# A change to a kernel

A Trainium2 kernel in raw Bass. Each change is traced through the code before it is run; then its result is given, and at the end why.

## The inputs

From the reference program:

~~~python
kernel_name = 'mk_prb_d4_jaxref_r8_d48a6e'
~~~

The reference program's inputs, by name, type and shape:

~~~text
L0_attn_x: float32 [4, 512, 128]
L0_attn_Wq: float32 [128, 128]
L0_attn_Wk: float32 [128, 128]
L0_attn_Wv: float32 [128, 128]
L0_attn_Wo: float32 [128, 128]
L0_attn_W_down_kv: float32 [128, 32]
L0_attn_W_up_k: float32 [32, 128]
L0_attn_W_up_v: float32 [32, 128]
L0_ffn_U1: float32 [128, 32]
L0_ffn_V1: float32 [32, 512]
L0_ffn_b1: float32 [512]
L0_ffn_U2: float32 [512, 32]
L0_ffn_V2: float32 [32, 128]
L0_ffn_b2: float32 [128]
L1_attn_u: float32 [128]
L1_attn_W: float32 [384, 128]
L1_attn_b: float32 [384]
L1_attn_gamma: float32 [128]
L1_attn_beta: float32 [128]
L1_ffn_w_gate: float32 [352, 128]
L1_ffn_w_up: float32 [352, 128]
L1_ffn_w_down: float32 [128, 352]
L2_attn_basis_q: float32 [32, 128]
L2_attn_phase_q: float32 [128, 32]
L2_attn_amp_q: float32 [128, 32]
L2_attn_basis_k: float32 [32, 128]
L2_attn_phase_k: float32 [128, 32]
L2_attn_amp_k: float32 [128, 32]
L2_attn_basis_v: float32 [32, 128]
L2_attn_phase_v: float32 [128, 32]
L2_attn_amp_v: float32 [128, 32]
L2_attn_basis_o: float32 [32, 128]
L2_attn_phase_o: float32 [128, 32]
L2_attn_amp_o: float32 [128, 32]
L2_ffn_router_w: float32 [128, 32]
L2_ffn_w_gate: float32 [32, 128, 96]
L2_ffn_w_up: float32 [32, 128, 96]
L2_ffn_w_down: float32 [32, 96, 128]
L2_ffn_sh_gate: float32 [128, 256]
L2_ffn_sh_up: float32 [128, 256]
L2_ffn_sh_down: float32 [256, 128]
L2_ffn_sh_gate_w: float32 [128, 1]
L3_attn_wq: float32 [128, 128]
L3_attn_bq: float32 [128]
L3_attn_wk: float32 [128, 128]
L3_attn_bk: float32 [128]
L3_attn_wv: float32 [128, 128]
L3_attn_bv: float32 [128]
L3_attn_wo: float32 [128, 128]
L3_attn_bo: float32 [128]
L3_attn_rot_cos: float32 [512, 4]
L3_attn_rot_sin: float32 [512, 4]
L3_ffn_Wg: float32 [128, 16]
L3_ffn_W1: float32 [16, 128, 256]
L3_ffn_b1: float32 [16, 256]
L3_ffn_W11: float32 [16, 128, 256]
L3_ffn_b11: float32 [16, 256]
L3_ffn_W2: float32 [16, 256, 128]
L3_ffn_b2: float32 [16, 128]
L3_ffn_Ws1: float32 [128, 512]
L3_ffn_bs1: float32 [512]
L3_ffn_Ws11: float32 [128, 512]
L3_ffn_bs11: float32 [512]
L3_ffn_Ws2: float32 [512, 128]
L3_ffn_bs2: float32 [128]
~~~

## The kernel

This version passes the check below. Parts that the changes do not touch are left out, as marked.

~~~python
import numpy as np
from contextlib import ExitStack
import concourse.bass as bass
from concourse import mybir
F32 = mybir.dt.float32
BF16 = mybir.dt.bfloat16
I32 = mybir.dt.int32
ALU = mybir.AluOpType
ACT = mybir.ActivationFunctionType
AX = mybir.AxisListType
NB, S, D = 4, 512, 128
NT = NB * S // 128
# ... lines 13 to 19 left out
        self.value, self.after = 0, {}
    def up(self, *event):
        self.value += self.by
        self.after[event] = self.value
        return self.sem, self.by
    def mark(self, *event):
        self.after[event] = self.value
# ... lines 27 to 29 left out
    def wait_ge(self, signal, *event):
        value = signal.after.get(event, 0) if self.dry else signal.after[event]
        if value > self.passed.get(signal, 0):
            self.passed[signal] = value
            self.e.wait_ge(signal.sem, value)
# ... lines 35 to 44 left out
def build(nc, ctx, T, out):
    def sb(name, shape, dt=F32):
        return ctx.enter_context(nc.sbuf_tensor(name, shape, dt))
    signals = []
    def signal(name, by=1):
        signals.append(Signal(ctx.enter_context(nc.semaphore(name)), by))
# ... lines 51 to 53 left out
    X = sb("X", [128, NT, D])
    XN = sb("XN", [128, NT, D])
    XT = sb("XT", [128, NB * S])
    YT = XN[:, :, :].rearrange("p n d -> p (n d)")
    RA = sb("RA", [128, 22528])
    RB = sb("RB", [128, 13824])
# ... lines 60 to 62 left out
    nmx = sb("nmx", [128, 3, 16])
# ... lines 64 to 93 left out
    bank = [PS[:, i, :] for i in range(8)]
# ... lines 95 to 158 left out
    IDX = RA[:, 8192:8256].bitcast(I32).rearrange("p (n j) -> p n j", j=4)
    WJ = RA[:, 8256:8320].rearrange("p (n j) -> p n j", j=4)
    TE = RA[0:1, 8320:8416].bitcast(I32)
    SG = RA[:, 8416:8432]
# ... lines 163 to 168 stand in the diff
    SELB = RA[0:54, 11136:12288].bitcast(BF16)
    B2 = W5[0:54, 2, 0:64].bitcast(BF16)
# ... lines 171 to 187 left out
    w3gu = RB[:, 0:9216].rearrange("p (e i) -> p e i", e=18)
    w3d = RB[:, 9216:13824].rearrange("p (c k) -> p c k", k=128)
# ... lines 190 to 198 left out
    W2S, W3S = loads("w2s"), loads("w3s")
# ... lines 200 to 206 left out
    GATH = [loads(f"gather{i}") for i in range(6)]
    STORE = loads("store")
    XT_P, SCORE, TURN, VALUE, MISC = (signal("pe_" + n) for n in ("xt", "score", "turn", "value", "misc"))
    FF_P, GATE_P, HID, XTURN, HTURN, DOWN = (signal("pe_" + n) for n in ("ff", "gate", "hid", "xturn", "hturn", "down"))
    LN, XT_V, CLIP, ROWMAX, MISC_V, PARTS_V, FIN, XW = (signal("dve_" + n) for n in ("ln", "xt", "clip", "rowmax", "misc", "parts", "fin", "x"))
    FF_V, GATE_V, SCAN, CARRY, ROUTE, GATED, YO_V, COMB = (signal("dve_" + n) for n in ("ff", "gate", "scan", "carry", "route", "gated", "yo", "comb"))
    SQ, XT_A, EXP, EVAC, MISC_A, FF_A, GATE_A, TANH, ROUTE_A = (signal("act_" + n) for n in ("sqrt", "xt", "exp", "evac", "misc", "ff", "gate", "tanh", "route"))
    STEP_H, XG_A, HT_A = signal("act_step"), signal("act_xg"), signal("act_ht")
    SET, PARTS_P, BIAS_P, NEGMAX = signal("pool_set"), signal("pool_parts"), signal("pool_bias"), signal("pool_negmax")
    TURN0 = 3
    VALUES0 = {(g, kt): 4 * g + 4 + TURN0 + min(kt, 2) if g < 15 else 67 for g in range(16) for kt in range(4)}
# ... lines 218 to 226 stand in the diff
            for i, name, half in ((0, "stats", 0), (1, "stats", 1), (2, "var", 0), (4, "scaled", 0), (5, "scaled", 1), (7, "features", 0)):
                todo.setdefault(q + i, []).append((name, b, half))
        q = READY3[0]
        for i in range(2):
            todo.setdefault(q + 8 + i, []).append(("prep", 0, i))
        for i in range(4):
            todo.setdefault(q + 11 + i, []).append(("split", i))
            todo.setdefault(q + 11 + i, []).append(("values", 0, i))
        return todo
    def beside(layer):
        lag = LAG
# ... lines 238 to 250 left out
        def slot(n, i, *task):
            todo.setdefault((n, i), []).append(task)
        for g in range(16):
# ... lines 254 to 256 left out
            slot(n, 3, "out4", g)
            slot(n + 1, 1, "divide", g)
            if g % 4 == 3:
                slot(n + 1, 3, "otok", g // 4)
                slot(n + 2, 2, "proj", g // 4)
                if layer == 2:
                    slot(n + 3, 0, "proj2", g // 4)
                slot(n + 3, 2, "add", g // 4)
        for b in range(1, 4):
            for i in range(3 if layer == 2 else 2):
                slot(16 * (b - 1) + 1 + i, 2, "prep", b, i)
            if layer == 2:
                slot(16 * (b - 1) + 13, 0, "values", b, 0)
            else:
                for i in range(4):
                    slot(16 * (b - 1) + lag + (0, 0, 1, 1)[i], (3, 3, 0, 0)[i], "values", b, i)
        return todo
    SIDE = {0: 7, 1: 7, 2: 2, 3: 2}
    def chunk(layer, k, j):
        return PC[:, (4 * k + j + 256 * (layer - 2)) % 12, :]
    def at(layer, k):
# ... lines 278 to 331 stand in the diff
    for i in range(6):
        for s_ in range(10):
# ... lines 334 to 374 left out
    def pe_program(pe):
        e = pe.e
        free = [[] for _ in range(8)]
        def claim(bk):
            for what, *event in free[bk]:
                pe.wait_ge(what, *event)
        def turned(bk, sources):
# ... lines 382 to 384 left out
        def mm(o, l, r, first=True, last=True):
            return e.matmul(o, l, r, start=first, stop=last)
        def to_features(layer, which=range(4)):
# ... lines 388 to 399 left out
        def early3(name, b, *more):
            if name == "features":
                features3(b)
            elif name == "prep":
                prep3(0, *more)
            elif name == "values" and more[0] == 0:
                prep3(0, 3)
            elif name == "w3":
                claim(2)
                pe.wait_ge(W3A, "all")
                turned(2, [W4[:, i, :] for i in range(4)]).then_inc(*MISC.up("w3"))
                free[2] = [(MISC_V, "w3")]
        def wait_xt(layer, b):
            pe.wait_ge(XT_A if b % 2 else XT_V, layer, b)
# ... lines 414 to 604 left out
        def attention0():
            for n in range(64 + 10):
                s, h, k = (n // 4) % 4, n % 4, n - TURN0
                for u in range(2):
# ... lines 609 to 615 left out
                    if 0 <= k < 64:
                        for kt in (2 * u, 2 * u + 1):
# ... lines 618 to 620 left out
                            turned(bk, [Y[k % 4][:, qt, 128 * kt:128 * kt + 128] for qt in range(4)]).then_inc(*TURN.up(k, kt))
# ... lines 622 to 624 left out
                if n == 65:
                    claim(0)
                    pe.wait_ge(W1, "all")
                    turned(0, [Wl1[:, c, :] for c in range(3)]).then_inc(*GATE_P.up("w"))
# ... lines 629 to 644 left out
        def ranks(lx, layer):
# ... lines 646 to 648 left out
            pe.wait_ge(ROUTE, "counts", lx)
# ... lines 650 to 655 left out
        rows = {}
        def expert_step(lx, task):
            name = task[0]
            nsh, G, f, XGT = len(shared[lx]), groups[lx], ffs[lx], XGTs[lx]
            if name == "hidden":
# ... lines 661 to 663 left out
                if i == 0:
                    pe.wait_ge((W2S, W3S)[lx], "all")
                    if lx:
                        pe.wait_ge(B3DN, "all")
                        pe.wait_ge(B2DN, "all")
# ... lines 669 to 677 stand in the diff
                    for g in range(G):
                        r = G * (i - nsh) + g
                        o = bank[bk][:, 2 * f * g:2 * f * g + 2 * f]
                        if not pe.dry:
                            ins = mm(o, XGT[:, i % 2, 128 * g:128 * g + 128], RB[:, bass.ds(rows[r][0], 2 * f)], True, lx == 0)
                            if lx:
                                ins = mm(o, SELB[:, bass.ds(rows[r][2], 128)], BI[:, :], False, True)
# ... lines 685 to 687 left out
                free[bk] = [(TANH, lx, i), (GATED, lx, i)]
            elif name == "turned":
                i = task[1]
                claim(2)
                pe.wait_ge(ROUTE, "te", lx)
                for g in range(G):
                    r = G * (i - nsh) + g
                    if not pe.dry:
                        v = nc.values_load(TE[0:1, r:r + 1], engines=[mybir.EngineType.PE], min_val=0, max_val=nexps[lx] - 1,
                                           skip_runtime_bounds_check_because="a count of experts, cut to the last one on the chip")
                        rows[r] = (e.snap(v * (2 * f)), e.snap(v * (128 * ((f + 127) // 128)) + dn0s[lx]), e.snap(v * 128) if lx else None)
                    pe.wait_ge(XGIN[r // 2 % 3], lx, r // 2)
                    ins = e.transpose(bank[2][:, 128 * g:128 * g + 128], XG[:, r // 2 % 3, r % 2, :], ident[:, :])
                ins.then_inc(*XTURN.up(lx, i))
# ... lines 702 to 708 stand in the diff
                pe.wait_ge(GATED, lx, i)
                for c in range(G * (f // m)):
                    ins = e.transpose(bank[bk][0:m, 128 * c:128 * c + 128], HB[:, i % 2, m * c:m * c + m], ident[:, :])
                ins.then_inc(*HTURN.up(lx, i))
# ... lines 713 to 726 stand in the diff
                        mm(o, SELB[:, 128 * be:128 * be + 128], B2, True, False)
                    elif lx and not pe.dry:
                        mm(o, SELB[:, bass.ds(rows[r][2], 128)], B2, True, False)
                    for c in range(nc_):
                        lhs = HT[0:m, i % 2, nc_ * g + c, :]
                        if i < nsh:
                            ins = mm(o, lhs, shared[lx][i][3][c], c == 0 and lx == 0, c == nc_ - 1)
                        elif pe.dry:
                            ins = e
# ... lines 736 to 747 stand in the diff
                free[bk] = [(ROWMAX, layer, n, i)]
            if 0 <= k < 64:
# ... lines 750 to 756 left out
                value(layer, k - 1)
            if at_ in LOGITS:
# ... lines 759 to 766 stand in the diff
        to_features(0, (0,))
        prep0_first()
# ... lines 769 to 773 left out
        def tokens1(b):
            claim(4 + b)
            pe.wait_ge(LN, "out2", 4 * b + 3)
            turned(4 + b, [XMs[b][:, j, :] for j in range(4)]).then_inc(*XT_P.up(1, b))
            free[4 + b] = [(XT_V, 1, b)]
        def gates1(b):
            for c in range(3):
# ... lines 781 to 783 left out
                mm(bank[c], WT1[:, c, :], XT[:, bs(b)]).then_inc(*GATE_P.up(b, c))
# ... lines 785 to 792 left out
        def feed1(task):
            name = task[0]
            if name == "wave_t":
                claim(6)
                pe.wait_ge(FF_V, "wave", 9)
                turned(6, [am[:, 0:96], am[:, 96:128], bas[0:96, 0, :], bas[0:32, 1, :]]).then_inc(*MISC.up("wT"))
                free[6] = [(MISC_A, "baT")]
            elif name == "wt":
# ... lines 801 to 803 left out
                if i < 2:
                    turned(0, [(wg_r, wu_r)[i][:, c, :] for c in range(3)]).then_inc(*FF_P.up("wt", i))
                else:
                    turned(0, [wd_r[:, 128 * c:128 * c + (128 if c < 2 else 96)] for c in range(3)]).then_inc(*FF_P.up("wt", i))
                free[0] = [(FF_A, "wt", i)]
            elif name == "xt":
# ... lines 810 to 812 left out
                turned(7, [xq[:, n, :], xq[:, n + 1, :]]).then_inc(*FF_P.up("xt", n))
                free[7] = [(FF_A, "xt", n)]
            elif name == "mm":
# ... lines 816 to 820 left out
                mm(bank[u][:, 0:352], xqT[:, 128 * (n % 4):128 * (n % 4) + 128], wgT).then_inc(*FF_P.up("gate", n))
# ... lines 822 to 824 left out
            elif name == "ht":
# ... lines 826 to 829 left out
                turned(4 + u, [hq[:, u, 128 * c:128 * c + (128 if c < 2 else 96)] for c in range(3)]).then_inc(*FF_P.up("ht", n))
# ... lines 831 to 840 left out
        for t in range(S):
            for task in between.get(t, ()):
                feed1(task)
        for b in range(4):
            back_to_x(1, b)
# ... lines 846 to 852 stand in the diff
        changes = [0]
        def norm(layer, source, target, ready):
# ... lines 855 to 862 left out
            e.tensor_scalar(sd[:, :], mv[:, :, 1], 1e-5, None, ALU.add).then_inc(*LN.up("var", layer))
# ... lines 864 to 868 left out
        def x_last(n):
            if n in written:
                dve.wait_ge(XW, *written[n])
        def to_features(layer, which=(0, 2)):
            for i in which:
                dve.wait_ge(XT_P, layer, i)
                e.tensor_copy(XT[:, 512 * i:512 * i + 512], bank[4 + i]).then_inc(*XT_V.up(layer, i))
        def values(layer, b, part=0):
# ... lines 877 to 910 left out
        def aside(layer, task):
# ... lines 912 to 917 left out
            elif name == "divide":
# ... lines 919 to 926 left out
                if hg == 0 and (layer == 3 or g >= 4):
                    last = group(layer, g - 1)
# ... lines 929 to 1010 left out
        def routing(lx, layer):
# ... lines 1012 to 1017 left out
            def up(*event):
                return ROUTE.up(*event)
# ... lines 1020 to 1025 left out
                e.tensor_copy(E[:, :, ne], L[:, :, ne]).then_inc(*up("gate"))
# ... lines 1027 to 1093 left out
            e.tensor_scalar(eqk, V8[:, :, 0:k], -1.0, None, ALU.add).then_inc(*up())
            yield
            dve.wait_last(ROUTE)
# ... lines 1097 to 1102 left out
            dve.wait_last(ROUTE)
            e.tensor_reduce(EQ[0:1, 0:ntile], cm, AX.X, ALU.add).then_inc(*up())
            yield
            dve.wait_last(ROUTE)
            e.tensor_scalar(EQ[0:1, 0:ntile], EQ[0:1, 0:ntile], float(ne - 1), None, ALU.min).then_inc(*up())
            yield
            dve.wait_last(ROUTE)
# ... lines 1110 to 1115 left out
            dve.wait_last(ROUTE)
            e.tensor_reduce(sd[:, :], ev, AX.X, ALU.add).then_inc(*up())
            yield
            dve.wait_last(ROUTE)
            e.reciprocal(rs[:, :], sd[:, :]).then_inc(*up())
            yield
            dve.wait_last(ROUTE)
# ... lines 1123 to 1125 left out
            for j in range(k):
                dve.wait_last(ROUTE)
                e.tensor_tensor(eq, vs, V8[:, :, j:j + 1].broadcast_to([128, 16, ne]), ALU.is_equal).then_inc(*up())
                yield
                dve.wait_last(ROUTE)
                e.tensor_tensor(eq, eq, ev, ALU.mult).then_inc(*up())
                yield
                dve.wait_last(ROUTE)
                e.tensor_reduce(WJ[:, :, j], eq, AX.X, ALU.add).then_inc(*up())
                yield
            if ncol > ne:
                dve.wait_ge(ROUTE_A, "gate")
                e.tensor_scalar(SG[:, :], E[:, :, ne], 0.25, 0.25, ALU.mult, ALU.add).then_inc(*up())
                yield
            dve.wait_last(ROUTE)
            e.tensor_scalar(WJ[:, :, 0:k], WJ[:, :, 0:k], 0.5, None, ALU.mult).then_inc(*up("done", lx))
            yield
        def expert_step(lx, task):
            name = task[0]
            nsh, G, f = len(shared[lx]), groups[lx], ffs[lx]
# ... lines 1146 to 1166 stand in the diff
                else:
                    if i - nsh >= 3:
                        dve.wait_ge(YOUT[i % 3], lx, i - 3)
                    e.tensor_copy(YOs[lx][:, i % 3, :], o[:, 0:128 * G]).then_inc(*YO_V.up(lx, i))
            elif name == "combine":
                i = task[1]
                n, j = i // topk[lx], i % topk[lx]
                dve.wait_ge(GATH[i % 6], lx, i)
                x_last(n)
                dve.wait_ge(ROUTE, "done", lx)
                e.scalar_tensor_tensor(out=X[:, n, :], in0=XG[:, i % 6 // 2, i % 2, :], scalar=WJ[:, n, j:j + 1], in1=X[:, n, :],
                                       op0=ALU.mult, op1=ALU.add).then_inc(*XW.up("routed", lx, i))
                written[n] = ("routed", lx, i)
        route = [routing(0, 2), routing(1, 3)]
        def step(layer, n, i):
            lx = layer - 2
            if n < 64:
                g, c = n // 4, 4 * (n % 4) + i
# ... lines 1185 to 1197 stand in the diff
        def rope(dst, src, np_, *event):
            s4 = src.rearrange("p (g j r) -> p g j r", j=4, r=2)
# ... lines 1200 to 1213 left out
            e.tensor_tensor(d4[:, :, :, 1], d4[:, :, :, 1], t4, ALU.add).then_inc(*MISC_V.up(*event))
        def early3(name, b, *more):
            tiles = range(4 * b, 4 * b + 4)
            t = slice(4 * b, 4 * b + 4)
            if name == "w3":
                dve.wait_ge(MISC, "w3")
                e.tensor_copy(w3t, bank[2][:, 0:256]).then_inc(*MISC_V.up())
                e.tensor_copy(wT[:, 256:512], bank[2][:, 256:512]).then_inc(*MISC_V.up("w3"))
            elif name == "rope":
                dve.wait_ge(W3A, "all")
                if b == 0:
                    rope(wT[:, 0:256], w3t, 128)
                else:
                    rope(br3, brow[:, 0:256], 1, "rope")
            elif name == "stats":
                for n in tiles[2 * more[0]:2 * more[0] + 2]:
                    x_last(n)
                    e.bn_stats(st[:, n, :], X[:, n, :]).then_inc(*LN.up())
            elif name == "var":
                dve.wait_last(LN)
                for n in tiles:
                    e.bn_aggr(mv[:, n, :], st[:, n, :]).then_inc(*LN.up())
                dve.wait_last(LN)
                e.tensor_scalar(sd[:, t], mv[:, t, 1], 1e-5, None, ALU.add).then_inc(*LN.up("var", 3, b))
            elif name == "scaled":
                dve.wait_ge(SQ, 3, b)
                dve.wait_ge(SCAT, 0, "all")
                if more[0] == 0:
                    e.reciprocal(rs[:, t], sd[:, t]).then_inc(*LN.up())
                    dve.wait_last(LN)
                for n in tiles[2 * more[0]:2 * more[0] + 2]:
                    scaled(n, X, XN, "out", 3, n)
            elif name == "features":
                if b % 2 == 0:
                    dve.wait_ge(XT_P, 3, b)
                    e.tensor_copy(XT[:, bs(b)], bank[FEATURES3[b]]).then_inc(*XT_V.up(3, b))
            elif name == "split":
                split(3, b)
            elif name == "values":
                values(3, 0, *more)
# ... lines 1254 to 1295 left out
        e.tensor_copy(low[:, 2, :], bank[5][0:32, :]).then_inc(*FF_V.up("down", 0))
# ... lines 1297 to 1313 left out
        last = tokens1(range(12, 16))
# ... lines 1315 to 1378 left out
        def feed1(task):
# ... lines 1380 to 1393 left out
            elif name == "h":
                n, s = task[1:]
                u = n % 2
                if s == 0:
                    dve.wait_ge(FF_A, "tanh", n)
                    e.scalar_tensor_tensor(out=hs[:, u, :], in0=hs[:, u, :], scalar=1.0, in1=bank[u][:, 0:352],
                                           op0=ALU.add, op1=ALU.mult).then_inc(*FF_V.up("h", n, 0))
# ... lines 1401 to 1412 left out
        for t in range(S):
            sc = SC[:, t % 2, :]
            dve.wait_ge(TANH, t)
            dve.wait_last(CARRY)
            e.tensor_tensor_scan(sc, RA[:, 16 * t:16 * t + 16], RA[:, 8192 + 16 * t:8192 + 16 * t + 16], 0.0, ALU.mult, ALU.subtract).then_inc(*SCAN.up(t))
# ... lines 1418 to 1429 left out
        norm(2, X, XN, lambda: dve.wait_last(XW))
        dve.wait_last(FF_V)
        for n in range(NT):
            scaled(n, X, XN, "out", 2, n)
        to_features(2)
# ... lines 1435 to 1441 stand in the diff
        def root(layer):
            act.wait_ge(LN, "var", layer)
            e.sqrt(sd[:, :], sd[:, :]).then_inc(*SQ.up(layer))
        def to_features(layer):
            for i in (1, 3):
                act.wait_ge(XT_P, layer, i)
                e.copy(XT[:, 512 * i:512 * i + 512], bank[4 + i]).then_inc(*XT_A.up(layer, i))
# ... lines 1449 to 1480 left out
        def prep3(b, i):
# ... lines 1482 to 1486 left out
            else:
                act.wait_ge(MISC, "v", 3, b)
                part = i - 3
# ... lines 1490 to 1539 left out
        def attention0():
            for n in range(64 + 10):
# ... lines 1542 to 1562 left out
                for task in side[0].get(n, ()):
                    aside(0, task)
        def expert_step(lx, task):
            name = task[0]
            nsh, G, f = len(shared[lx]), groups[lx], ffs[lx]
# ... lines 1568 to 1579 stand in the diff
                if i - nsh >= 2:
                    act.wait_ge(HID, lx, i - 2)
# ... lines 1582 to 1588 stand in the diff
                if i >= 2:
                    act.wait_ge(DOWN, lx, i - 2)
                e.copy(HT[0:m, i % 2, 0:c, :], bank[3 + i % 2][0:m, 0:128 * c].rearrange("p (c k) -> p c k", k=128)).then_inc(*HT_A.up(lx, i))
        def step(layer, n, i):
            lx, k, at_ = layer - 2, n - LAG, 4 * n + i - ROUTE_LATE[layer]
            if 0 <= k < 64:
                if i == 0 and (k >= 3 or lx):
                    last = at(layer, k - 3)
                    act.wait_ge(VALUE, last[0], last[1] // 4, last[1] % 4)
                act.wait_ge(SCORE, layer, "w", k, i)
                e.activation(chunk(layer, k, i), bank[(1, 5)[i % 2]], ACT.Exp).then_inc(*EXP.up(layer, k, i))
            if at_ == GATE_AT and lx == 0:
                act.wait_ge(ROUTE, "gate")
                e.activation(E[:, :, 32], E[:, :, 32], ACT.Tanh, scale=0.5).then_inc(*ROUTE_A.up("gate"))
# ... lines 1603 to 1610 stand in the diff
        def early3(name, b, *more):
            if name == "var":
                act.wait_ge(LN, "var", 3, b)
                t = slice(4 * b, 4 * b + 4)
                e.sqrt(sd[:, t], sd[:, t]).then_inc(*SQ.up(3, b))
            elif name == "features":
                if b % 2:
                    act.wait_ge(XT_P, 3, b)
                    e.copy(XT[:, bs(b)], bank[FEATURES3[b]]).then_inc(*XT_A.up(3, b))
            elif name == "prep":
                prep3(0, *more)
            elif name == "values":
                prep3(0, 3 + more[0])
        L = LG[:, 0:16 * 40].rearrange("p (n e) -> p n e", n=16)
        E = LG[:, 640:640 + 16 * 36].rearrange("p (n e) -> p n e", n=16)
        def feed0_beside(b, i):
# ... lines 1627 to 1632 left out
            elif i < 5:
                c = i - 1
                act.wait_ge(FF_P, "hid", b, c)
                act.wait_ge(FF_P, "down", b - 1)
                e.activation(Hb[:, c, :], bank[7], ACT.Identity, bias=b1c[:, c:c + 1]).then_inc(*FF_A.up("raw", b, c))
            elif i == 6:
                act.wait_ge(FF_P, "down", b)
                act.wait_ge(FF_P, "out", b - 1)
                e.copy(low[:, 2, :], bank[7][0:32, :]).then_inc(*FF_A.up("down", b))
# ... lines 1642 to 1670 left out
        def feed1(task):
            name = task[0]
            if name == "sin":
                act.wait_ge(FF_V, "wave", 5)
                e.activation(nn, rr, ACT.Sin, scale=0.5).then_inc(*MISC_A.up("sin"))
# ... lines 1676 to 1695 left out
            elif name == "tanh":
                n = task[1]
                act.wait_ge(FF_P, "gate", n)
                if n >= 2:
                    act.wait_ge(FF_V, "h", n - 2, 11)
                e.activation(hs[:, n % 2, :], bank[n % 2][:, 0:352], ACT.Tanh, scale=0.5).then_inc(*FF_A.up("tanh", n))
# ... lines 1702 to 1714 left out
        e.activation(D1[:, 0, :, 1:3], a0[:, :].unsqueeze(2).broadcast_to([128, 4, 2]), ACT.Tanh).then_inc(*TANH.up(0))
        for t in range(S):
            if t + 1 < S:
                act.wait_ge(SCAN, t)
                sv = SC[:, t % 2, :].rearrange("p (b e) -> p b e", e=4)
                e.activation(D1[:, t + 1, :, 1:3], sv[:, :, 3:4].broadcast_to([128, 4, 2]), ACT.Tanh).then_inc(*TANH.up(t + 1))
            for task in between.get(t, ()):
                feed1(task)
        FF_A.mark("end1")
        root(2)
# ... lines 1725 to 1731 stand in the diff
            if i == 0:
                pool.wait_ge(MISC_A, "k", layer, b)
# ... lines 1734 to 1743 left out
        def expert_step(lx, task):
            name, k = task[0], topk[lx]
            if name == "gather":
                i = task[1]
                n, j = i // k, i % k
                if i == 0:
                    for u in range(3):
                        pool.wait_ge(YOUT[u], lx, "all")
                        pool.wait_ge(XGIN[u], lx, "all")
                    pool.wait_ge(XTURN, lx, items[lx] - 1)
                if i >= 6:
                    pool.wait_ge(XW, "routed", lx, i - 6)
                e.indirect_dma_start(XG[:, i % 6 // 2, i % 2, :], None, yd[lx],
                                     bass.IndirectOffsetOnAxis(ap=IDX[:, n, j:j + 1], axis=0)).then_inc(*GATH[i % 6].up(lx, i))
        def scatter(lx, i):
            if i == 0:
                pool.wait_ge(ROUTE, "index", lx)
# ... lines 1761 to 1764 left out
        def biases():
            pool.wait_ge(SEL, "all")
            e.tensor_copy(SELB[:, :], SLt[:, :]).then_inc(*BIAS_P.up("sel"))
# ... lines 1768 to 1776 left out
            e.tensor_tensor(BFu, BFu, BFu, ALU.add).then_inc(*BIAS_P.up())
# ... lines 1778 to 1784 left out
            e.tensor_tensor(BPu[:, 2, :], BFu, BPu[:, 1, :], ALU.subtract).then_inc(*BIAS_P.up("all"))
        def step(layer, n, i):
            at_ = 4 * n + i - ROUTE_LATE[layer] - SCATTER_FROM
            if at_ >= 0:
# ... lines 1789 to 1796 stand in the diff
            if n % 16 in (3, 4, 5, 6) and n < 48:
                part_of(layer, n // 16 + 1, n % 16 - 3)
# ... lines 1799 to 1823 left out
        e.memset(D1[:, 0, :, 0], 0.0).then_inc(*SET.up())
        e.memset(D1[:, 511:513, :, 3], 0.0).then_inc(*SET.up("ones1"))
# ... lines 1826 to 1832 stand in the diff
            if layer or b:
                sp.wait_ge(PARTS_P if b else PARTS_V, layer, b)
            d = scr[layer, b]
            if layer == 0 and b == 0:
                for w in range(2):
                    sp.wait_ge(PARTS_V, *((0, 0) if w else ("q", 0)))
# ... lines 1839 to 1848 left out
        def stack(layer, g):
            b, u = g // 4, g % 4
            sp.wait_ge(SPLIT_OUT[b % 2], layer, b)
            if layer == 0 and g >= 4:
                sp.wait_ge(SCORE, 0, 4 * g - 13, 1)
            elif layer == 3 or g >= 4:
                last = at(layer, 4 * g - 13)
                sp.wait_ge(SCORE, last[0], "w", last[1], 3)
# ... lines 1857 to 1861 left out
            if layer == 2 and b == 0:
                sp.wait_ge(ONES, "all")
# ... lines 1864 to 1870 left out
        def step(layer, n, i):
            lx = layer - 2
            if i == 0:
# ... lines 1874 to 1879 left out
                    split_out(3, n // 16 + 1, range(4 * q, 4 * q + 4))
                if layer == 2 and n == 1:
# ... lines 1882 to 1890 stand in the diff
                split_out(3, 0, range(2 * q, 2 * q + 2))
                if q == 7:
                    stack(3, 0)
        def weights(lx, i):
            if i < 0:
                return
            if i == 0:
                sp.wait_ge(ROUTE, "done", lx)
                if lx == 0:
                    sp.wait_ge(BIAS_P, "all")
                    sp.wait_ge(B2UP, "all")
                    sp.wait_ge(B3UP, "all")
            if lx == 0:
                if i < 2:
                    e.dma_start(s2gu[:, 256 * i:256 * i + 256], T["L2_ffn_" + ("sh_gate", "sh_up")[i]]).then_inc(*W2S.up())
                elif i == 2:
                    e.dma_start(s2d, T["L2_ffn_sh_down"].rearrange("(c p) h -> p c h", p=128)).then_inc(*W2S.up("all"))
                elif i < 19:
                    c, w = (i - 3) // 2, (i - 3) % 2
                    e.dma_start(w2gu[:, 4 * c:4 * c + 4, 96 * w:96 * w + 96],
                                T["L2_ffn_" + ("w_gate", "w_up")[w]][4 * c:4 * c + 4, :, :].rearrange("e h i -> h e i")).then_inc(*W2.up())
                elif i < 23:
# ... lines 1913 to 1930 stand in the diff
            for i, n in enumerate("qkv"):
                e.dma_start(brow[:, 128 * i:128 * i + 128], T["L3_attn_b" + n].rearrange("(p c) -> p c", p=1)).then_inc(*W3A.up())
# ... lines 1933 to 1942 left out
        def bias_parts():
            sp.wait_ge(BIAS_P, "b3")
            e.dma_start(d_b3.rearrange("c e k -> e c k"), BPt[:, :, :]).then_inc(*B3UP.up("all"))
            sp.wait_ge(BIAS_P, "all")
            e.dma_start(d_b2.rearrange("c e k -> e c k"), BPu).then_inc(*B2UP.up("all"))
            sp.wait_ge(B3UP, "all")
            e.dma_start(BI, d_b3.rearrange("c e k -> (c e) k")).then_inc(*B3DN.up("all"))
            sp.wait_ge(B2UP, "all")
            e.dma_start(B2, d_b2.rearrange("c e k -> (c e) k")).then_inc(*B2DN.up("all"))
        def expert_step(lx, task):
            name = task[0]
            nsh, G = len(shared[lx]), groups[lx]
            if name == "rows":
                r = task[1]
                u = r // 2 % 3
                sp.wait_ge(SCAT, lx, "all")
                if r >= 6:
                    sp.wait_ge(XTURN, lx, nsh + (r - 5) // G)
                elif lx:
                    sp.wait_ge(XW, "routed", 0, 16 * topk[0] - 1)
                e.dma_start(XG[:, u, :, :], xd[lx][128 * r:128 * r + 256, :].rearrange("(t p) d -> p t d", p=128)).then_inc(*XGIN[u].up(lx, r // 2))
                XGIN[u].mark(lx, "all")
            elif name == "down" and task[1] >= nsh:
                i = task[1]
                r = G * (i - nsh)
                sp.wait_ge(YO_V, lx, i)
                e.dma_start(yd[lx][128 * r:128 * r + 128 * G, :].rearrange("(t p) d -> p t d", p=128),
                            YOs[lx][:, i % 3, :].rearrange("p (t d) -> p t d", d=128)).then_inc(*YOUT[i % 3].up(lx, i))
                YOUT[i % 3].mark(lx, "all")
        xin = T["L0_attn_x"].rearrange("b s d -> (b s) d").rearrange("(n p) d -> p n d", p=128)
        e.dma_start(X[:, 0:4, :], xin[:, 0:4, :]).then_inc(*X0_IN.up("all"))
# ... lines 1974 to 1976 left out
        e.dma_start(X[:, 4:16, :], xin[:, 4:16, :]).then_inc(*X_IN.up("all"))
# ... lines 1978 to 1992 left out
        sp.wait_ge(SET, "oneb")
        e.dma_start(d_ones.rearrange("c h t -> (c h t)").rearrange("(p k) -> p k", p=128), oneb[:, 0:48]).then_inc(*ONES.up("all"))
        attention0()
        sp.wait_ge(MISC, "kv", 3)
# ... lines 1997 to 2002 left out
        sp.wait_ge(SET, "rb")
# ... lines 2004 to 2008 left out
        sp.wait_ge(GATE_P, 3, 2)
# ... lines 2010 to 2017 left out
        sp.wait_ge(SET, "otok")
# ... lines 2019 to 2021 left out
        sp.wait_ge(MISC, "x", 1, 3)
        sp.wait_ge(FF_A, "end1")
        sp.wait_ge(FF_V, "end1")
# ... lines 2025 to 2031 stand in the diff
    for run in (pe_program, dve_program, act_program, pool_program, sp_program):
        run(Engine(Count(), dry=True))
# ... lines 2034 to 2037 left out
    def _(e):
        pe_program(Engine(e))
    @block.vector
    def _(e):
        dve_program(Engine(e))
    @block.scalar
    def _(e):
        act_program(Engine(e))
    @block.gpsimd
    def _(e):
        pool_program(Engine(e))
    @block.sync
    def _(e):
# ... lines 2051 to 2086 left out
~~~

## The check

Each version is built for the chip and then run in the instruction-level simulator with its race detector on. The run must end, and the outputs must be finite and agree with the reference within bounds. A version can fail by a data race, a semaphore race, a deadlock, NaN or inf, wrong values, a read of memory that it has not written, or a refusal by the build. The simulator fills memory that was never written with NaN and refuses most reads of bytes that still belong to an earlier tile.

## Change 1, to the kernel above

~~~diff
--- before.py
+++ after.py
@@ -163,6 +163,7 @@
     XG = RA[:, 8448:9216].rearrange("p (u t k) -> p u t k", u=3, t=2)
     HB = RA[:, 9472:9984].rearrange("p (u k) -> p u k", u=2)
     HT = RA[:, 9984:10496].rearrange("p (u c k) -> p u c k", u=2, c=2)
+    HTs = RA[:, 9984:10496].rearrange("p (u k) -> p u k", u=2)
     XGTs = (RB[:, 11008:11520].rearrange("p (u k) -> p u k", u=2), RA[:, 9216:9472].rearrange("p (u k) -> p u k", u=2))
     YOs = (RB[:, 11520:12288].rearrange("p (u k) -> p u k", u=3), RA[:, 10496:10880].rearrange("p (u k) -> p u k", u=3))
     BI = RA[0:54, 10880:11136].bitcast(BF16)
@@ -218,9 +219,7 @@
     PREP0 = (1, 2, 4, 5, 13)
     FEED0 = {2 + 21 * (b - 1) + at: (b, i) for b in range(1, 4) for i, at in enumerate((0, 3, 5, 7, 9, 12, 15, 18))}
     LAG, STEPS, LEAD = 6, 64 + 8 + 6, 64
-    READY3 = (208, 231, 255, 295)
-    FEATURES3 = (2, 2, 3, 4)
-    SPLIT3 = READY3[0] + 16
+    FEATURES3 = (2, 2, 2, 2)
     def early3():
         todo = {116: [("w3", 0)], 124: [("rope", 0)], 128: [("rope", 1)]}
         for b, q in enumerate(READY3):
@@ -278,54 +277,71 @@
         return (layer, k) if k >= 0 else (layer - 1, k + 64)
     def group(layer, g):
         return (layer, g) if g >= 0 else (layer - 1, g + 16)
-    early = early3()
     prep_steps = {0: 5, 2: 4, 3: 4}
     side = {layer: beside(layer) for layer in (0, 2, 3)}
     shared = ([(n, s2gu, 256, [s2d[:, c, :] for c in range(2)], None) for n in range(16)],
               [(n, w3gu[:, 16 + s_, :], 256, [w3d[:, 32 + 2 * s_ + c, :] for c in range(2)], 16 + s_) for n in range(16) for s_ in range(2)])
     topk, ntiles, nexps, ffs, dn0s, groups = (4, 2), (NT2, NT3), (32, 16), (96, 256), (6656, 9216), (2, 1)
     items = [len(shared[lx]) + ntiles[lx] // groups[lx] for lx in range(2)]
-    def expert_steps(lx):
+    def expert_steps(lx, part):
         nsh, G, ni = len(shared[lx]), groups[lx], items[lx]
-        steps = [[("hidden", 0)], [("gated", 0)]]
-        for i in range(ni):
+        first, end = ((0, ni), ((0, nsh), (nsh, ni))[part])[lx]
+        steps = [[("rows", r)] for r in (0, 2) if first]
+        steps += [[("turned", first + u)] for u in range(2) if first]
+        steps += [[("hidden", first)], [("gated", first)]]
+        for i in range(first, end):
             r = G * (i - nsh + 4)
-            steps.append(([("rows", r)] if r >= 0 and r % 2 == 0 and r < ntiles[lx] else []) + [("hturned", i)])
-            steps.append([("hidden", i + 1)] if i + 1 < ni else [])
-            steps.append(([("gated", i + 1)] if i + 1 < ni else []) + ([("turned", i + 2)] if nsh <= i + 2 < ni else []))
-            steps.append([("down", i)])
-        steps += [[] for _ in range(10)]
+            steps.append(([("rows", r)] if end > nsh and r >= 0 and r % 2 == 0 and r < ntiles[lx] else []) + ([("hidden", i + 1)] if i + 1 < end else []))
+            steps.append(([("turned", i + 2)] if nsh <= i + 2 < end else []) + ([("gated", i + 1)] if i + 1 < end else []))
+            if i >= nsh:
+                steps.append([("hturned", i)])
+            steps.append([("down", i)] if i < nsh else [("down", i - 1)] if i > nsh else [])
+        return steps + ([[("down", end - 1)]] if end > nsh else [])
+    def gather_steps(lx):
         pairs = 16 * topk[lx]
-        for i in range(pairs + 6):
-            steps.append(([("combine", i - 6)] if i >= 6 else []) + ([("gather", i)] if i < pairs else []))
-            steps += [[]] if lx or i < 22 else [[], []]
-        return steps
-    def spread(steps, first, rate):
-        slots, credit, at = {}, 0.0, 0
-        for n in range(first, STEPS):
-            for i in range(4):
-                credit += rate
-                while credit >= 1.0:
-                    credit -= 1.0
-                    slots.setdefault((n, i), []).extend(steps[at] if at < len(steps) else [])
-                    at += 1
-        return slots, [t for s in steps[at:] for t in s]
-    plan = {2: spread(expert_steps(0), 14, 2.05), 3: spread(expert_steps(1), 27, 2.25)}
-    assert not plan[2][1]
+        return [([("combine", i - 6)] if i >= 6 else []) + ([("gather", i)] if i < pairs else []) for i in range(pairs + 6)]
+    def spread(layer, steps, at, rate, earliest=lambda task: 0):
+        credit = 0.0
+        for tasks in steps:
+            while credit < 1.0 or at <= max([earliest(t) for t in tasks], default=0):
+                credit = min(credit + rate, 1.0 + rate)
+                at += 1
+            credit -= 1.0
+            plan[layer].setdefault(divmod(at - 1, 4), []).extend(tasks)
+        return at
+    plan = {2: {}, 3: {}}
+    last = spread(2, expert_steps(0, 0), 56, 2.05)
+    assert spread(2, gather_steps(0), last + 4, 0.95) <= 4 * STEPS
+    added = [max(4 * n + i for (n, i), tasks in plan[2].items() for t in tasks if t[0] == "combine" and t[1] // 16 == b) for b in range(4)]
+    READY3 = [max(added[b], 4 * (16 * b + 25) + 2, 4 * (48 + LAG) - 9) + 1 for b in range(4)]
+    SPLIT3 = READY3[0] + 16
+    early = early3()
+    def earliest(task):
+        if task[0] != "hidden" or task[1] >= len(shared[1]):
+            return 0
+        b = task[1] // 8
+        return READY3[b] + (10 if b < 3 else 40) - 4 * LEAD
+    spread(3, expert_steps(1, 0), READY3[0] + 18 - 4 * LEAD, 1.0, earliest)
+    last = spread(3, expert_steps(1, 1), READY3[3] + 65 - 4 * LEAD, 1.75)
+    assert spread(3, gather_steps(1), last + 4, 0.95) <= 4 * STEPS
+    busy = {n + LEAD * (layer - 2) for layer in (2, 3) for (n, i), tasks in plan[layer].items() for t in tasks if t[0] == "down"}
+    def max_bank(layer, n, i):
+        return 6 if n + LEAD * (layer - 2) in busy else (6, 0)[i % 2]
     LOGITS, ROUTE_FROM, GATE_AT, EXP_AT, RANK_AT, RANK_DONE, SCATTER_FROM, LOAD_FROM = (0, 2), 3, 4, 18, 24, 26, 37, 45
     ROUTE_LATE = {2: 0, 3: READY3[3] + 8 - 4 * LEAD}
-    def both(step, beside_step, early_step, rest):
+    def both(step, expert_step, beside_step, early_step):
         for n in range(LEAD + STEPS):
             now = [(layer, m) for layer, m in ((2, n), (3, n - LEAD)) if 0 <= m < STEPS]
             for i in range(4):
                 for layer, m in now:
                     step(layer, m, i)
+                for layer, m in ((2, n), (3, n - LEAD)):
+                    for task in plan[layer].get((m, i), ()):
+                        expert_step(layer - 2, task)
                 for layer, m in now:
                     beside_step(layer, m, i)
                 for task in early.get(4 * n + i, ()):
                     early_step(*task)
-        for task in plan[3][1]:
-            rest(1, task)
     between = {}
     def place(t, *tasks):
         between.setdefault(t, []).extend(tasks)
@@ -669,9 +685,13 @@
                         pe.wait_ge(BIAS_P, "sel")
                 if i < nsh:
                     n, wgu, f, down, be = shared[lx][i]
-                    ins = mm(bank[bk][:, 0:2 * f], XT[:, 128 * n:128 * n + 128], wgu, True, lx == 0)
                     if lx:
-                        ins = mm(bank[bk][:, 0:2 * f], SELB[:, 128 * be:128 * be + 128], BI[:, :], False, True)
+                        wait_xt(3, n // 4)
+                    for c in range(4):
+                        o = bank[bk][:, 128 * c:128 * c + 128]
+                        ins = mm(o, wgu[:, 128 * c:128 * c + 128], XT[:, 128 * n:128 * n + 128], True, lx == 0)
+                        if lx:
+                            ins = mm(o, BI[:, 128 * c:128 * c + 128], SELB[:, 128 * be:128 * be + 128], False, True)
                 else:
                     pe.wait_ge((W2, W3)[lx], "all")
                     pe.wait_ge(XG_A, lx, i)
@@ -702,7 +722,6 @@
                 free[2] = [(XG_A, lx, i)]
             elif name == "hturned":
                 i = task[1]
-                G, f = (1, shared[lx][i][2]) if i < nsh else (G, f)
                 m = min(f, 128)
                 bk = 3 + i % 2
                 claim(bk)
@@ -713,14 +732,13 @@
                 free[bk] = [(HT_A, lx, i)]
             elif name == "down":
                 i = task[1]
-                bk = 3 + i % 2
                 G, f = (1, shared[lx][i][2]) if i < nsh else (G, f)
                 m = min(f, 128)
                 nc_ = f // m
-                claim(bk)
-                pe.wait_ge(HT_A, lx, i)
+                claim(0)
+                pe.wait_ge(GATED if i < nsh else HT_A, lx, i)
                 for g in range(G):
-                    o = bank[bk][:, 128 * g:128 * g + 128]
+                    o = bank[0][:, 128 * g:128 * g + 128]
                     r = G * (i - nsh) + g
                     if lx and i < nsh:
                         be = shared[lx][i][4]
@@ -736,12 +754,12 @@
                         else:
                             ins = mm(o, lhs, RB[0:m, bass.ds(rows[r][1] + 128 * c, 128)], c == 0 and lx == 0, c == nc_ - 1)
                 ins.then_inc(*DOWN.up(lx, i))
-                free[bk] = [(XW, "shared", lx, i)] if i < nsh else [(YO_V, lx, i)]
+                free[0] = [(XW, "shared", lx, i)] if i < nsh else [(YO_V, lx, i)]
         def step(layer, n, i):
             lx, k, at_ = layer - 2, n - LAG, 4 * n + i - ROUTE_LATE[layer]
             if n < 64:
                 s, h = (n // 4) % 4, n % 4
-                bk = (6, 0)[i % 2]
+                bk = max_bank(layer, n, i)
                 claim(bk)
                 pe.wait_ge(STACK[s], layer, n // 4)
                 mm(bank[bk], stk[0:72, s, 0, h, 128 * i:128 * i + 128], stk[0:72, s, 1, h, :]).then_inc(*SCORE.up(layer, "max", n, i))
@@ -759,8 +777,6 @@
                 logits(lx, layer, LOGITS.index(at_))
             if at_ == RANK_AT:
                 ranks(lx, layer)
-            for task in plan[layer][0].get((n, i), ()):
-                expert_step(lx, task)
         def beside_step(layer, n, i):
             for task in side[layer].get((n, i), ()):
                 aside(layer, task)
@@ -846,7 +862,7 @@
         to_features(2)
         for i in range(4):
             prep2(0, i)
-        both(step, beside_step, early3, expert_step)
+        both(step, expert_step, beside_step, early3)
     def dve_program(dve):
         e = dve.e
         written = {}
@@ -1146,21 +1162,24 @@
             if name == "gated":
                 i = task[1]
                 bk = 3 + i % 2
-                G, f = (1, shared[lx][i][2]) if i < nsh else (G, f)
-                v = bank[bk][:, 0:2 * f * G].rearrange("p (g c k) -> p g c k", g=G, c=2)
-                hb = HB[:, i % 2, 0:f * G].rearrange("p (g k) -> p g k", g=G)
+                if i < nsh:
+                    hb, gate, up = HTs[:, i % 2, :], bank[bk][:, 0:256], bank[bk][:, 256:512]
+                else:
+                    v = bank[bk][:, 0:2 * f * G].rearrange("p (g c k) -> p g c k", g=G, c=2)
+                    hb, gate, up = HB[:, i % 2, 0:f * G].rearrange("p (g k) -> p g k", g=G), v[:, :, 0, :], v[:, :, 1, :]
                 dve.wait_ge(TANH, lx, i)
-                e.scalar_tensor_tensor(out=hb, in0=hb, scalar=1.0, in1=v[:, :, 0, :], op0=ALU.add, op1=ALU.mult).then_inc(*GATED.up())
+                e.scalar_tensor_tensor(out=hb, in0=hb, scalar=1.0, in1=gate, op0=ALU.add, op1=ALU.mult).then_inc(*GATED.up())
                 dve.wait_last(GATED)
-                e.tensor_tensor(hb, hb, v[:, :, 1, :], ALU.mult).then_inc(*GATED.up(lx, i))
+                e.tensor_tensor(hb, hb, up, ALU.mult).then_inc(*GATED.up(lx, i))
             elif name == "down":
                 i = task[1]
-                o = bank[3 + i % 2]
+                o = bank[0]
                 dve.wait_ge(DOWN, lx, i)
                 if i < nsh:
                     n = shared[lx][i][0]
                     x_last(n)
-                    dve.wait_ge(ROUTE, "done", lx)
+                    if lx == 0:
+                        dve.wait_ge(ROUTE, "done", 0)
                     e.scalar_tensor_tensor(out=X[:, n, :], in0=o[:, 0:128], scalar=0.5 if lx else SG[:, n:n + 1], in1=X[:, n, :],
                                            op0=ALU.mult, op1=ALU.add).then_inc(*XW.up("shared", lx, i))
                     written[n] = ("shared", lx, i)
@@ -1185,13 +1204,11 @@
                 if c == 0 and (lx or g >= 3):
                     dve.wait_ge(ROWMAX, "split", *group(layer, g - 3))
                 dve.wait_ge(SCORE, layer, "max", n, i)
-                e.tensor_reduce(nmx[:, (g + lx) % 3, c:c + 1], bank[(6, 0)[i % 2]], AX.X, ALU.max, negate=True).then_inc(*ROWMAX.up(layer, n, i))
+                e.tensor_reduce(nmx[:, (g + lx) % 3, c:c + 1], bank[max_bank(layer, n, i)], AX.X, ALU.max, negate=True).then_inc(*ROWMAX.up(layer, n, i))
             quarter[lx] = 4 * n + i - ROUTE_LATE[layer]
             if quarter[lx] >= ROUTE_FROM:
                 for _ in range(3):
                     next(route[lx], None)
-            for task in plan[layer][0].get((n, i), ()):
-                expert_step(lx, task)
         def beside_step(layer, n, i):
             for task in side[layer].get((n, i), ()):
                 aside(layer, task)
@@ -1435,7 +1452,7 @@
         for i in range(4):
             split(2, i)
         values(2, 0)
-        both(step, beside_step, early3, expert_step)
+        both(step, expert_step, beside_step, early3)
         XW.mark("end")
     def act_program(act):
         e = act.e
@@ -1568,12 +1585,16 @@
             if name == "hidden":
                 i = task[1]
                 bk = 3 + i % 2
-                G, f = (1, shared[lx][i][2]) if i < nsh else (G, f)
-                v = bank[bk][:, 0:2 * f * G].rearrange("p (g c k) -> p g c k", g=G, c=2)
                 act.wait_ge(HID, lx, i)
-                if i >= 2:
-                    act.wait_ge(HTURN, lx, i - 2)
-                e.activation(HB[:, i % 2, 0:f * G].rearrange("p (g k) -> p g k", g=G), v[:, :, 0, :], ACT.Tanh, scale=0.5).then_inc(*TANH.up(lx, i))
+                if i < nsh:
+                    if i >= 2:
+                        act.wait_ge(DOWN, lx, i - 2)
+                    e.activation(HTs[:, i % 2, :], bank[bk][:, 0:256], ACT.Tanh, scale=0.5).then_inc(*TANH.up(lx, i))
+                else:
+                    if i - nsh >= 2:
+                        act.wait_ge(HTURN, lx, i - 2)
+                    v = bank[bk][:, 0:2 * f * G].rearrange("p (g c k) -> p g c k", g=G, c=2)
+                    e.activation(HB[:, i % 2, 0:f * G].rearrange("p (g k) -> p g k", g=G), v[:, :, 0, :], ACT.Tanh, scale=0.5).then_inc(*TANH.up(lx, i))
             elif name == "turned":
                 i = task[1]
                 act.wait_ge(XTURN, lx, i)
@@ -1582,7 +1603,6 @@
                 e.copy(XGTs[lx][:, i % 2, :], bank[2][:, 0:128 * G]).then_inc(*XG_A.up(lx, i))
             elif name == "hturned":
                 i = task[1]
-                G, f = (1, shared[lx][i][2]) if i < nsh else (G, f)
                 m = min(f, 128)
                 c = G * (f // m)
                 act.wait_ge(HTURN, lx, i)
@@ -1603,8 +1623,6 @@
             if at_ == EXP_AT:
                 act.wait_ge(ROUTE, "shifted", lx)
                 e.activation(E[:, :, 0:nexps[lx]], L[:, :, 0:nexps[lx]], ACT.Exp).then_inc(*ROUTE_A.up("exp", lx))
-            for task in plan[layer][0].get((n, i), ()):
-                expert_step(lx, task)
         def beside_step(layer, n, i):
             for task in side[layer].get((n, i), ()):
                 aside(layer, task)
@@ -1725,7 +1743,7 @@
         to_features(2)
         for i in range(4):
             prep2(0, i)
-        both(step, beside_step, early3, expert_step)
+        both(step, expert_step, beside_step, early3)
     def pool_program(pool):
         e = pool.e
         def part_of(layer, b, i):
@@ -1789,8 +1807,6 @@
                 for s_ in range(3 * at_ // 2, 3 * (at_ + 1) // 2):
                     if s_ < 16 * topk[layer - 2]:
                         scatter(layer - 2, s_)
-            for task in plan[layer][0].get((n, i), ()):
-                expert_step(layer - 2, task)
         def beside_step(layer, n, i):
             if i < 3:
                 return
@@ -1826,7 +1842,7 @@
         e.memset(RB[:, 0:768], 0.0).then_inc(*SET.up("rb"))
         e.memset(Otok[:, :, :], 0.0).then_inc(*SET.up("otok"))
         e.memset(ones, 1.0).then_inc(*SET.up("ones"))
-        both(step, beside_step, lambda *task: None, expert_step)
+        both(step, expert_step, beside_step, lambda *task: None)
     def sp_program(sp):
         e = sp.e
         def split_out(layer, b, which=range(16)):
@@ -1882,9 +1898,9 @@
                     third_layer()
                 if layer == 2 and n == 10:
                     bias_parts()
+                if layer == 2 and n == 50:
+                    shared3()
             weights(lx, 4 * n + i - ROUTE_LATE[layer] - LOAD_FROM)
-            for task in plan[layer][0].get((n, i), ()):
-                expert_step(lx, task)
         def beside_step(layer, n, i):
             q = 4 * n + i - SPLIT3
             if layer == 2 and 0 <= q < 8:
@@ -1913,18 +1929,19 @@
                     c = i - 19
                     e.dma_start(w2d[:, 8 * c:8 * c + 8, :], T["L2_ffn_w_down"][8 * c:8 * c + 8, :, :].rearrange("e i h -> i e h")).then_inc(*W2.up("all"))
                 return
-            if i < 2:
-                e.dma_start(w3gu[:, 16:18, 256 * i:256 * i + 256], T["L3_ffn_" + ("Ws1", "Ws11")[i]].rearrange("h (s i) -> h s i", s=2)).then_inc(*W3S.up())
-            elif i == 2:
-                e.dma_start(w3d[:, 32:36, :], T["L3_ffn_Ws2"].rearrange("(c p) h -> p c h", p=128)).then_inc(*W3S.up("all"))
-            elif i < 19:
-                c, w = (i - 3) // 2, (i - 3) % 2
+            if i < 16:
+                c, w = i // 2, i % 2
                 e.dma_start(w3gu[:, 2 * c:2 * c + 2, 256 * w:256 * w + 256],
                             T["L3_ffn_" + ("W1", "W11")[w]][2 * c:2 * c + 2, :, :].rearrange("e h i -> h e i")).then_inc(*W3.up())
-            elif i < 27:
-                c = i - 19
+            elif i < 24:
+                c = i - 16
                 e.dma_start(w3d[:, 4 * c:4 * c + 4, :],
                             T["L3_ffn_W2"][2 * c:2 * c + 2, :, :].rearrange("e i h -> (e i) h").rearrange("(c p) h -> p c h", p=128)).then_inc(*W3.up("all"))
+        def shared3():
+            sp.wait_ge(DOWN, 0, items[0] - 1)
+            for i in range(2):
+                e.dma_start(w3gu[:, 16:18, 256 * i:256 * i + 256], T["L3_ffn_" + ("Ws1", "Ws11")[i]].rearrange("h (s i) -> h s i", s=2)).then_inc(*W3S.up())
+            e.dma_start(w3d[:, 32:36, :], T["L3_ffn_Ws2"].rearrange("(c p) h -> p c h", p=128)).then_inc(*W3S.up("all"))
         def third_layer():
             for i, n in enumerate("qkvo"):
                 e.dma_start(W4[:, i, :], T["L3_attn_w" + n]).then_inc(*W3A.up())
@@ -2025,7 +2042,7 @@
         sp.wait_ge(XW, "x", 1, 3)
         split_out(2, 0)
         stack(2, 0)
-        both(step, beside_step, lambda *task: None, expert_step)
+        both(step, expert_step, beside_step, lambda *task: None)
         sp.wait_ge(XW, "end")
         e.dma_start(out.rearrange("b s d -> (b s) d").rearrange("(n p) d -> p n d", p=128), X[:, :, :]).then_inc(*STORE.up("all"))
         sp.wait_ge(STORE, "all")
~~~

### Trace

1. The hunks in order.
 - HTs: a second view of RA 9984:10496.
 - FEATURES3 becomes bank 2 four times; the READY3 and SPLIT3 constants go.
 - `expert_steps` takes a part, `gather_steps` is separate, and `spread` takes a start slot and a rate. READY3 is computed, and `busy`/`max_bank` are new.
 - `both` calls `expert_step` between step and beside_step, including for negative layer-3 n.
 - PE hidden for shared items writes transposed output in four 128-column chunks of bank 3/4.
 - hturned is for routed items only; down moves to bank 0.
 - DVE gated writes HTs, and shared down of layer 3 drops the ROUTE wait.
 - ACT tanh writes HTs after DOWN i-2.
 - Each engine's plan loop in `step` goes.
 - SP gains `shared3` at layer 2, n == 50; `weights` for layer 3 has 24 loads (W3 only).

2. Shared hidden, shapes. `mm(o, wgu[:, 128 * c:128 * c + 128], XT[...])` yields [f chunk, tokens]. Chunks 0 and 1 are gate (columns 0:256), 2 and 3 are up. Bias is `BI.T @ SELB`, the transpose of the former product. Each chunk's start=True clears the whole bank's written-bits (Trainium skill, PSUM page), but the previous chunk's group is already finished, and cleared bits leave data in place. HTs[:, u, 0:256] is HT[:, u, 0:2, :], the layout that `lhs = HT[0:m, i % 2, nc_ * g + c, :]` reads. This is consistent.

3. Could HTs be overwritten while down reads it? Shared i waits for `DOWN, lx, i - 2`. Item 0 of layer 3 has no such wait, but it waits HID(1,0). PE reached that through W3S, which SP issues after `sp.wait_ge(DOWN, 0, items[0] - 1)`. Closed.

4. Can `shared3` hang? It runs at slot 200. TE has 96 entries; if NT2 is 96, layer 2 has 16 + 48 = 64 items and 2 + 48 + 192 + 1 = 243 lists. At 2.05 per slot from 56 they end at slot 174, before 200. Its targets, RB 8192:9216 and 13312:13824, overlap layer 2's w2d, which PE has finished reading at that DOWN. Closed on that NT2.

5. READY3. Gathers start near 179; the last combine is near 252. READY3[3] = max(252, 4*73+2, 207) + 1 = 295, so ROUTE_LATE[3] = 295 + 8 - 256 = 47. READY3[0] = 208. Part 0 of layer 3 starts at slot -30 of layer 3, which `both` does serve. hidden(24) is held to 295 + 40 - 256 = 79, clear of the logits at 47 and 49. From slot 79, two lists go at once and one per slot after, so down(31) lands at 104.

6. Bank 0 for down: `claim(0)` waits for the max's ROWMAX, or XW/YO_V of the previous down. In a busy n both maxima use bank 6, claimed against ROWMAX of the slot before, which DVE does in its own step. PE and DVE use the same `max_bank`. Closed.

7. Layer-2 join of scatter and rows. rows(0) is list 38, slot 75; SP waits SCAT "all" there. Scatter 63 is at_ 42, slot 79, in Pool's step, ahead of the part_of at n = 19, i = 3. PE's turned(16) is list 45, slot 78, and holds PE until then. Pool's printed path to slot 79 needs nothing later from PE or SP. Closed on the printed lines.

8. Layer-3 join of weights and routed items. Loads: `weights(lx, 4 * n + i - ROUTE_LATE[layer] - LOAD_FROM)` gives index = slot - 92. Indices 0 to 15 are gate/up, 16 to 23 are w3d, one per slot, so the last is issued by SP at slot 115. `W3.up("all")` is repeated from index 16, and the event holds the value after the last one: 24 loads.

9. Part 1 starts at 295 + 65 - 256 = 104, rate 1.75. Lists: 0 rows 0; 1 rows 2; 2 turned 32; 3 turned 33; 4 hidden 32; 5 gated 32; 6 rows 4 and hidden 33; 7 turned 34 and gated 33; 8 hturned 32; 9 empty; 10 hidden 34; 11 turned 35 and gated 34; 12 hturned 33; 13 down 32. By credit:
 - 104: list 0 (left .75)
 - 105: 1, 2 (.5)
 - 106: 3, 4 (.25)
 - 107: 5, 6 (0)
 - 108: 7 (.75)
 - 109: 8, 9 (.5)
 - 110: 10, 11 (.25)
 - 111: 12, 13 (0).
 The cap of 2.75 is not reached.

10. Does PE's hidden(32) at slot 106 get its weights? It does `pe.wait_ge((W2, W3)[lx], "all")`, so it needs SP's loads through index 23, slot 115. PE stands there; that is harmless only if SP can walk from 106 to 115 without PE.
 - rows 4 at 107: SCAT "all" (last scatter, at_ 21, is Pool slot 105) and XW of layer 2; both met.
 - down 32 at 111: `elif name == "down" and task[1] >= nsh`, 32 >= 32, so SP runs `sp.wait_ge(YO_V, lx, i)`.

11. Who raises YO_V(1, 32)? DVE's down copy, after `dve.wait_ge(DOWN, lx, i)`; DOWN(1, 32) is a PE instruction behind hidden(32) in PE's stream. At slot 111 SP has issued only index 111 - 92 = 19; indices 20 to 23 belong to slots 112 to 115, behind this wait. So PE waits for W3 loads that SP has not issued, and SP waits for a result that PE gives only after them.

12. Is the count sensitive to hidden constants? Both ends ride on READY3[3]: PE's wait is at +67, SP's down at +72, the last load at +8 + 45 + 23 = +76. NT2 and NT3 cancel out. In the former plan the 32 shared items came first, from n = 27, so SP's first routed down lay well past the loads. Layer 2 closes: its loads end at 67, before hidden(16) near 79.

13. Weighing. The transposed hidden and the bank moves hold; the layer-3 cycle between W3 "all" and YO_V(1, 32) holds on every schedule, since both are fixed orders on in-order queues. The forecast is that the run gets into layer 3's routed experts and stops there, with PE on W3 and SP on YO_V.

Verdict before the run: it deadlocks (chance of passing: 4 in 100).

### Result

The version deadlocked.

~~~text
DeadlockException: Deadlock detected!
simulate(): machine quiescent with 19 timeline(s) still parked — deadlock:
  core 0 I-17692: parked on SemWait { wait: SyncWait { sync_type: semaphore, id: 147, ant_name: Some("pe_score"), wait_mode: sem_ge_imm, wait_value: Some(831), wait_reg: None }, receive_overhead_ns: 7 }
  core 0 I-22289: parked on SemWait { wait: SyncWait { sync_type: semaphore, id: 153, ant_name: Some("pe_hid"), wait_mode: sem_ge_imm, wait_value: Some(97), wait_reg: None }, receive_overhead_ns: 8 }
[cut]
~~~

## Trying a fix

Steps 10 and 11 found this. With 64 layer-2 items, `pe_hid` 97 is HID(1, 32), the hidden where PE waits for W3; `pe_score` 831 likely is slot 107's max. The message is cut before SP. Part 1 must start late enough that slot READY3[3] + 76 - 256 holds hidden(32).

~~~diff
--- before.py
+++ after.py
@@ -323,5 +323,5 @@
         return READY3[b] + (10 if b < 3 else 40) - 4 * LEAD
     spread(3, expert_steps(1, 0), READY3[0] + 18 - 4 * LEAD, 1.0, earliest)
-    last = spread(3, expert_steps(1, 1), READY3[3] + 65 - 4 * LEAD, 1.75)
+    last = spread(3, expert_steps(1, 1), READY3[3] + 74 - 4 * LEAD, 1.75)
     assert spread(3, gather_steps(1), last + 4, 0.95) <= 4 * STEPS
     busy = {n + LEAD * (layer - 2) for layer in (2, 3) for (n, i), tasks in plan[layer].items() for t in tasks if t[0] == "down"}
~~~

List 4, hidden(32), moves to slot 115. SP issues load 23 in `step` of that slot, before any expert task, and reaches down(32) only at 120. Thus PE never has to be overtaken by SP. If NT3 is 48, 199 lists end near 227 and the gathers near 272, under 312. `busy` follows the plan. The remaining risk is a race or wrong values in the bank moves, hidden so far behind the hang. Chance of passing: 77 in 100.

The patched version deadlocked.

~~~text
DeadlockException: Deadlock detected!
simulate(): machine quiescent with 7 timeline(s) still parked — deadlock:
  Core 0: PE waits for ACT, ACT waits for PE.
  Core 0: PE is stuck at I-8810 (TensorLoad, kernel.py:716): act_misc (Sem177) is 148 and must be >= 152. ACT I-22554 (TensorCopy, kernel.py:1511) would add 1, but comes 3 instructions after I-22550, where ACT is stuck; 24 more instructions would add to it.
  Core 0: ACT is stuck at I-22550 (TensorCopy, kernel.py:1603): pe_xturn (Sem154) is 67 and must be >= 68. PE I-8812 (Matmult, kernel.py:720) would add 1, but comes 1 instruction after I-8810, where PE is stuck; 28 more instructions would add to it.
[cut]
~~~

### A second try, on top of the first

The first fault is gone: hidden(32) passed, and a fault that it hid shows. `pe_xturn` 68 is 48 layer-2 turns plus 20, so ACT waits for turned(51). That is list 75 of part 1, at slot 113 + 43 = 156, layer 3's n = 39, i = 0. `beside` puts "values" of batch 3 at (38, 3) for parts 0 and 1 and at (39, 0) for 2 and 3. PE likely issues the whole V product into bank 2 at part 0, as its `early3` does, so `claim(2)` in turned(51) wants the last `act_misc` of part 3 (152, at 148). ACT reaches that only after its own turned(51), since `both` runs experts before `beside_step`. A repair can keep any turned out of that window. Putting all four parts in one slot does so for every plan; another start would merely dodge it.

~~~diff
--- before.py
+++ after.py
@@ -269,5 +269,5 @@
             else:
                 for i in range(4):
-                    slot(16 * (b - 1) + lag + (0, 0, 1, 1)[i], (3, 3, 0, 0)[i], "values", b, i)
+                    slot(16 * (b - 1) + lag + 1, 0, "values", b, i)
         return todo
     SIDE = {0: 7, 1: 7, 2: 2, 3: 2}
~~~

Turned(51) now precedes the V product on PE and all four parts on ACT, so no expert task stands between bank 2's filling and its emptying. Parts 0 and 1 move one slot later, long before batch b's first value at n = 16 * b + 7. Layer 0 reads its side table by n alone, so it likely does not use this line. Batch 0's early parts meet no turned. The risk left is a left-out wait tied to the old slots, or a race later in layer 3. Chance of passing: 71 in 100.

The patched version passed the check.

The pass confirms that both cycles are gone in the patched version, which was not run on a chip. The patch cures both; the change stays whole. It gives up nine slots of part 1's start and one slot for parts 0 and 1 of "values". "Part 1 must start late enough" is too strong: other placements of the loads, or a start at + 69, also put the last load before SP's down(32) in printed order. That PE fills bank 2 at part 0 was guessed from `early3`. Batch 0's parts still span four slots there.

## Why change 1 failed

Two rules decide the case, both from fixed order on in-order queues.

First, every load that PE waits for has to be issued before SP waits on a result that lies behind PE's wait. Before the change the 32 shared items ran from slot 108, so SP's first routed down, at slot 167, followed the last load, at slot 118. The change runs the shared items earlier, as part 0, and so starts the routed ones at slot 104, before the loads end.

Second, between PE's filling of a bank and the last emptying of it, no task may stand that claims the bank on PE and that the emptying engine waits for. `both` runs expert tasks before `beside_step`, so "values" spread over two slots leaves room for a turned. In the earlier kernel, from slot 108 at rate 2.25, layer 3's first turned was list 124, at slot 163, past that window. Part 1's earlier turns fell into it. That PE fills the bank at the first part rests on left-out lines, so this is likely.

A chip would hang too (not run): the Trainium skill's page on debugging hangs names unsatisfiable semaphore waits as a cause.

The trace in hindsight. The forecast of a deadlock was right, and so was the place. Steps 8 to 11 decide it, and their slots recount correctly, as do the +67, +72 and +76 of step 12.

The trace stopped at the first cycle. It did not lay part 1's turned tasks against the "values" slots of `beside`, where a second deadlock lay. With the start at 104, list 91, which is turned(55), falls on slot 156 as well, so that fault was not brought in by the first try's shift.

Step 4 is false in "Its targets, RB 8192:9216 and 13312:13824, overlap layer 2's w2d": from `dn0s`, w2d covers 6656:10752, so the second range lies past it. Step 6 is false in "both maxima": a busy n has four, all in bank 6. Neither touches the finding. Step 4 made its total depend on NT2 being 96; the HID count supports that.

Step 7 rests partly on Pool lines that are left out. The messages do not print SP's wait, so YO_V as its exact stop in the first run remains likely.

To carry over. When a change reschedules work across in-order engines, place on one slot axis the consumer's wait for a set of loads, the loader's last issue, and the loader's first wait on a result that lies behind the consumer's wait; the last issue must come before the loader's wait. Do the same for each shared bank: no rescheduled task that claims it, and that the emptying engine waits for, may fall between its filling and its last emptying.
